# A change to a kernel

A Trainium2 kernel in raw Bass. Each change is traced through the code before it is run; then its result is given, and at the end why.

## The inputs

From the reference program:

~~~python
kernel_name = 'mk_gnn_resnorm_d2_gnn_r8_0d7f06'
~~~

The reference program's inputs, by name, type and shape:

~~~text
x: float32 [12500, 128]
src: int32 [212500]
dst: int32 [212500]
edge_attr_128: float32 [212500, 128]
L0_gnn_WQ: float32 [128, 128]
L0_gnn_WK: float32 [128, 128]
L0_gnn_WV: float32 [128, 128]
L0_gnn_WE: float32 [128, 128]
L0_gnn_bn_gamma: float32 [128]
L0_gnn_bn_beta: float32 [128]
L1_gnn_W: float32 [128, 128]
L1_gnn_att_src: float32 [128]
L1_gnn_att_dst: float32 [128]
L1_gnn_bias_gat: float32 [128]
L1_gnn_W1: float32 [128, 128]
L1_gnn_b1: float32 [128]
L1_gnn_g1: float32 [128]
L1_gnn_be1: float32 [128]
L1_gnn_W2: float32 [128, 128]
L1_gnn_b2: float32 [128]
L1_gnn_g2: float32 [128]
L1_gnn_be2: float32 [128]
~~~

## The kernel

This version passes the check below. Parts that the changes do not touch are left out, as marked.

~~~python
from contextlib import ExitStack
import concourse.bass as bass
from concourse import mybir
F32 = mybir.dt.float32
I32 = mybir.dt.int32
ALU = mybir.AluOpType
ACT = mybir.ActivationFunctionType
AX = mybir.AxisListType.X
P = 128
D = 128
H = 8
DH = D // H
N = 12500
E = 212500
G = 512
NG = -(-N // G)
NP = NG * G
T = G // P
CE = 512
K = CE // P
U = 4
NC = -(-(-(-E // CE)) // U) * U
CR = 104
CJ = NC // CR
W = 64
SG = N // NG
ROW1 = 132
LAST = E - (NC - 1) * CE
# ... lines 29 to 34 stand in the diff
CLIP = 5.0
assert NG * SG == N and CR * CJ == NC and LAST % K == 0 and NG % 2 == 1
WQ, WK, WV, WE, W1G, WM1, WM2 = range(7)
(GAMMA0, BETA0, ASRC, ADST, BGAT, B1, G1, BE1, B2, G2, BE2) = range(11)
class Steps:
    def __init__(self, eng, sem, start=0):
        self.eng, self.sem, self.start, self.n = eng, sem, start, 0
    def ordered(self, ins):
        self.n += 1
        ins.then_inc(self.sem, 1)
# ... lines 45 to 50 stand in the diff
        body(turn * 2 + 1, 1)
    body(NG - 1, 0)
def over_chunks(eng, body, last):
    with eng.Fori(0, last // U - 1) as turn:
        for u in range(U):
            body(turn * U + u, u, False)
    for u in range(U):
        body(last - U + u, u, True)
def at(i, n):
    return bass.ds(i * n, n)
# ... lines 61 to 63 left out
def before(i, slot, each, slots):
    return (i - slot) * (each // slots)
def landed(i, slot, each, slots):
    return before(i, slot, each, slots) + each
# ... lines 68 to 95 left out
def prologue(nc, m, dst_rows, dst_cols, weights, vectors):
    with ExitStack() as ctx:
        sem = lambda name: ctx.enter_context(nc.semaphore(name))
# ... lines 99 to 157 left out
def project(nc, m, x):
    with ExitStack() as ctx:
        sem = lambda name: ctx.enter_context(nc.semaphore(name))
# ... lines 161 to 163 left out
        stored = [sem(f"qkv_stored{s}") for s in range(2)]
        turned, copied, kept = sem("x_turned"), sem("xt_copied"), sem("xt_kept")
        projected, q_out, kv_out = sem("projected"), sem("q_out"), sem("kv_out")
        xn = sb("xn", [P, 2, T, D])
        xt = sb("xt", [P, 2, G])
        q = sb("q", [P, 2, T, D])
        kv = sb("kv", [P, 2, T, 2 * D])
        ps_xt = ps("ps_xt", [P, 2, G])
        ps_qkv = ps("ps_qkv", [P, T, G])
        xg = x.rearrange("(g k p) d -> g p k d", k=T, p=P)
        qg = m["q_table"].rearrange("(g k p) d -> g p k d", k=T, p=P)
        kvg = m["kv_table"].rearrange("(g k p) d -> g p k d", k=T, p=P)
        wqkv = m["w"][:, WQ:WV + 1, :].rearrange("p a d -> p (a d)")
# ... lines 177 to 210 stand in the diff
            over_groups(pe, body)
        @block.scalar
# ... lines 213 to 222 stand in the diff
        def _(dve):
# ... lines 224 to 231 stand in the diff
    with ExitStack() as ctx:
        sem = lambda name: ctx.enter_context(nc.semaphore(name))
        sb = lambda name, shape, dt=F32: ctx.enter_context(nc.sbuf_tensor(name, shape, dt))
        ps = lambda name, shape: ctx.enter_context(nc.psum_tensor(name, shape, F32))
        passed = sem("passed0")
        src_in = [sem(f"src_in{u}") for u in range(U)]
        edge_in = [sem(f"edge_in{u}") for u in range(U)]
        kv_in = [sem(f"kv_in{u}") for u in range(U)]
        hot_ready, turned, copied = sem("hot_ready"), sem("edges_turned"), sem("edges_copied")
        spread, gated, scored = sem("spread"), sem("gated"), sem("scored")
        weighed, valued, summed, added = sem("weighed"), sem("valued"), sem("summed"), sem("added")
# ... lines 243 to 252 left out
        pex = sb("pex", [P, 2, K, D])
        ps_eat = ps("ps_eat", [P, CE])
        ps_hott = ps("ps_hott", [P, CE])
        ps_eh = ps("ps_eh", [P, 2, K, D])
        ps_q = ps("ps_q", [P, 2, K, D])
        ps_sum = ps("ps_sum", [P, 2, CE])
        src_c = src.rearrange("(c p k) -> c p k", p=P, k=K)
        ea_c = edges[0:(NC - 1) * CE].rearrange("(c p k) d -> c p (k d)", p=P, k=K)
        ea_last = edges[(NC - 1) * CE:E].rearrange("(p k) d -> p (k d)", k=K)
        block = ctx.enter_context(nc.Block())
# ... lines 263 to 268 stand in the diff
                if last:
                    sp.dma_start(ea[0:LAST // K, u].rearrange("p k d -> p (k d)"), ea_last).then_inc(edge_in[u], 16)
                else:
                    sp.dma_start(ea[:, u].rearrange("p k d -> p (k d)"),
                                 row(ea_c, c)).then_inc(edge_in[u], 16)
            def load_window(c, u):
                base = sp.value_load(m["base_row"][0:1, bass.ds(c, 1)], min_val=0, max_val=N - 1)
                sp.dma_start(qw[:, u], m["q_table"][bass.ds(base, W), :]).then_inc(edge_in[u], 16)
            for u in range(U):
                load_src(u, u)
            for u in range(U):
                load_edges(u, u)
                load_window(u, u)
# ... lines 282 to 288 stand in the diff
            over_chunks(sp, body, NC - U)
        @block.gpsimd
        def _(pool):
            def gather(c, u):
                pool.wait_ge(src_in[u], landed(c, u, 16, U))
                alone(pool, passed)
                for k in range(K):
                    nc.gpsimd.indirect_dma_start(
                        out=kv[:, u, k], out_offset=None, in_=m["kv_table"],
                        in_offset=bass.IndirectOffsetOnAxis(ap=idx[:, u, k:k + 1], axis=0)).then_inc(kv_in[u], 16)
# ... lines 299 to 305 stand in the diff
        def _(pe):
# ... lines 307 to 313 stand in the diff
                    mm = nc.tensor.transpose(ps_hott[0:W, at(k, P)], hot[:, u, k], m["ident"][:])
# ... lines 315 to 323 stand in the diff
                    mm = nc.tensor.matmul(ps_eh[:, b, k], eat[:, b, at(k, P)], m["w"][:, WE], start=True, stop=True)
                mm.then_inc(spread, 1)
            def sum_up(c, u):
                b = u % 2
                pe.wait_ge(valued, c + 1)
                for k in range(K):
                    nc.tensor.matmul(ps_sum[:, b, 0:W], kv[:, u, k, D:2 * D], hot[:, u, k], start=(k == 0), stop=(k == K - 1))
                for k in range(K):
                    mm = nc.tensor.matmul(ps_sum[:, b, W:2 * W], pex[:, b, k], hot[:, u, k],
                                          start=(k == 0), stop=(k == K - 1))
                mm.then_inc(summed, 1)
            turn(0, 0)
            turn(1, 1)
            spread_out(0, 0, True)
            def body(c, u, peeled):
                if not (peeled and c + 2 >= NC):
                    turn(c + 2, (u + 2) % U)
                if not (peeled and c + 1 >= NC):
                    spread_out(c + 1, (u + 1) % U)
                sum_up(c, u)
            over_chunks(pe, body, NC)
        @block.scalar
        def _(act):
            def copy_out(c, u, first=False):
# ... lines 348 to 361 stand in the diff
            copy_out(1, 1, True)
            weigh(0, 0, True)
            def body(c, u, peeled):
                if not (peeled and c + 2 >= NC):
                    copy_out(c + 2, (u + 2) % U)
                if not (peeled and c + 1 >= NC):
                    weigh(c + 1, (u + 1) % U)
            over_chunks(act, body, NC)
        @block.vector
        def _(dve):
            def one_hot(c, u):
                nc.vector.tensor_tensor(hot[:, u],
                                        m["dst_local"][:, bass.ds(c, 1), :].rearrange("p a k -> p (a k)")
                                        .unsqueeze(2).to_broadcast([P, K, W]),
                                        m["iota"][:].unsqueeze(1).to_broadcast([P, K, W]),
                                        ALU.is_equal).then_inc(hot_ready, 1)
# ... lines 378 to 390 stand in the diff
                nc.vector.tensor_scalar(score[:, b], score[:, b], CLIP, -CLIP, ALU.min, ALU.max).then_inc(scored, 1)
            def value(c, u):
                b = u % 2
                dve.wait_ge(weighed, c + 1)
                values = kv[:, u, :, D:2 * D]
                nc.vector.tensor_tensor(values, values, pex[:, b], ALU.mult).then_inc(valued, 1)
            def add_up(c, u):
# ... lines 398 to 405 stand in the diff
            nc.vector.memset(acc[:, 1], 0.0).then_inc(clear, 1)
            dve.wait_ge(clear, 2)
            one_hot(0, 0)
            one_hot(1, 1)
            attend(0, 0)
            value(0, 0)
            def body(c, u, peeled):
                if not (peeled and c + 2 >= NC):
                    one_hot(c + 2, (u + 2) % U)
                if not (peeled and c + 1 >= NC):
# ... lines 416 to 436 left out
def nodes0(nc, m):
    with ExitStack() as ctx:
        sem = lambda name: ctx.enter_context(nc.semaphore(name))
# ... lines 440 to 445 left out
        hn_ready, y_ready, y_turned = sem("hn_ready"), sem("y_ready"), sem("y_turned")
        ln_step, ln_ready, x1_ready = sem("ln_step"), sem("ln_ready"), sem("x1_ready")
        x1_turned, x1t_ready, multiplied = sem("x1_turned"), sem("x1t_ready"), sem("multiplied")
        row_ready, logit_read = sem("row_ready"), sem("logit_read")
        taken, kept = sem("taken"), sem("max_kept")
        x1t_out = [sem(f"x1t_out{s}") for s in range(2)]
        row_out = [sem(f"row_out{s}") for s in range(2)]
        acc, vec, w = m["acc"], m["vec"], m["w"]
        stats = sb("bn_slices", [P, NG, 6])
# ... lines 455 to 466 left out
        xl = sb("xl", [P, 2, T, ROW1])
        ad = sb("ad", [1, 2, G])
        logit = sb("logit", [P, G])
        ps_y = ps("ps_y", [P, T, D])
        ps_x1t = ps("ps_x1t", [P, G])
        ps_xl = ps("ps_xl", [P, T, 2 * D])
        ps_xlt = ps("ps_xlt", [P, G])
        ps_logit = ps("ps_logit", [P, G])
        ps_ad = ps("ps_ad", [P, G])
        table = m["xl_table"].rearrange("(g k p) d -> g p k d", k=T, p=P)
# ... lines 477 to 492 stand in the diff
            nc.gpsimd.memset(acc[:, 1], 1.0).then_inc(ones_set, 1)
            pool.wait_ge(ones_set, 1)
        @block.tensor
        def _(pe):
            nc.tensor.transpose(ps_x1t[:, 0:D], w[:, W1G], m["ident"][:]).then_inc(wt_turned, 1)
            pe.wait_ge(wt_copied, 1)
# ... lines 499 to 505 stand in the diff
            def turn_x1(g):
                pe.wait_ge(x1_ready, g + 1)
                for k in range(T):
                    mm = nc.tensor.transpose(ps_x1t[:, at(k, P)], x1[:, k], m["ident"][:])
# ... lines 510 to 517 stand in the diff
                for k in range(T):
                    mm = nc.tensor.matmul(ps_xl[:, k, 0:ROW1], x1t[:, s, at(k, P)], waug[:], start=True, stop=True)
                mm.then_inc(multiplied, 1)
            turn_y(0, 0)
            def body(g, s, last=False):
                turn_x1(g)
                if not last:
                    turn_y(g + 1, 1 - s)
                multiply(g, s)
            with pe.Fori(0, NG // 2) as turn:
                body(turn * 2, 0)
                body(turn * 2 + 1, 1)
            body(NG - 1, 0, True)
        @block.scalar
        def _(act):
            act.wait_ge(wt_turned, 1)
            nc.scalar.copy(w1gt[:], ps_x1t[:, 0:D]).then_inc(wt_copied, 1)
            act.wait_ge(bn_var, 1)
            nc.scalar.activation(dev[:], mv[:, 1:2], ACT.Sqrt, bias=m["eps"][:]).then_inc(bn_dev, 1)
            act.wait_ge(scale_ready, 1)
            def deviation(g):
# ... lines 539 to 560 stand in the diff
            batch_norm(1, 1)
            deviation(0)
            layer_norm(0, 0)
            def body(g, s, last=False, last_but_one=False):
                keep_x1t(g, s)
                if not (last or last_but_one):
                    batch_norm(g + 2, s)
                if not last:
                    deviation(g + 1)
                rows_out(g, s)
                if not last:
                    layer_norm(g + 1, 1 - s)
            with act.Fori(0, (NG - 3) // 2) as turn:
                body(turn * 2, 0)
                body(turn * 2 + 1, 1)
            body(NG - 3, 0)
            body(NG - 2, 1, last_but_one=True)
            body(NG - 1, 0, last=True)
        @block.vector
        def _(dve):
            with dve.Fori(0, NG, 1) as g:
                do = Steps(dve, h_step, g * 5).ordered
                part = acc[:, 0, at(g, G)]
                weight = y[:, 0]
                do(nc.vector.tensor_scalar(weight, acc[:, 1, at(g, G)], ATTN_EPS, None, ALU.add))
                do(nc.vector.reciprocal(weight, weight))
                do(nc.vector.tensor_tensor(part, part, weight, ALU.mult))
                do(nc.vector.tensor_tensor(part, part, acc[:, 2, at(g, G)], ALU.add))
                do(nc.vector.bn_stats(stats[:, bass.ds(g, 1)].rearrange("p a s -> p (a s)"), acc[:, 0, at(g, SG)]))
            do = Steps(dve, h_step, NG * 5).ordered
            nc.vector.bn_aggr(mv[:], stats[:].rearrange("p g s -> p (g s)")).then_inc(bn_var, 1)
            dve.wait_ge(bn_dev, 1)
            batch_norm_scale(nc, do, mv[:], dev[:], scale[:], shift[:],
# ... lines 594 to 601 left out
            def add_x(g, s):
                dve.wait_ge(hn_ready, g + 1)
                nc.vector.tensor_tensor(y[:, s], hn[:, s], acc[:, 2, at(g, G)], ALU.add).then_inc(y_ready, 1)
            def moments(g):
                dve.wait_ge(y_turned, g + 1)
                layer_norm_moments(nc, Steps(dve, ln_step, g * 2).ordered, lambda: alone(dve, passed), ps_y, lst, lmv).then_inc(ln_var, 1)
            def statistics(g, s):
                dve.wait_ge(ln_dev, g + 1)
                layer_norm_scale(nc, Steps(dve, ln_step, g * 2 + 1).ordered, lmv, ldev[:], lsc[:, s],
                                 lsh[:, s]).then_inc(ln_ready, 1)
# ... lines 612 to 621 stand in the diff
            moments(0)
            statistics(0, 0)
            def body(g, s, last=False, last_but_one=False):
                if not (last or last_but_one):
                    add_x(g + 2, s)
                if not last:
                    moments(g + 1)
                take(g)
                if not last:
                    statistics(g + 1, 1 - s)
            with dve.Fori(0, (NG - 3) // 2) as turn:
                body(turn * 2, 0)
                body(turn * 2 + 1, 1)
# ... lines 635 to 641 stand in the diff
        sb = lambda name, shape, dt=F32: ctx.enter_context(nc.sbuf_tensor(name, shape, dt))
        ps = lambda name, shape: ctx.enter_context(nc.psum_tensor(name, shape, F32))
        passed, passed_pe = sem("passed1"), sem("passed1_pe")
        src_in = [sem(f"src1_in{u}") for u in range(U)]
        ad_in = [sem(f"ad_in{u}") for u in range(U)]
        xl_in = [sem(f"xl_in{u}") for u in range(U)]
        logit_step, largest, turned, column = sem("logit_step"), sem("largest"), sem("max_turned"), sem("max_column")
        spread, max_step, shifted = sem("max_spread"), sem("max_step"), sem("shifted")
        weighed, summed, rescaled, added, set_up = sem("weighed1"), sem("summed1"), sem("rescaled"), sem("added1"), sem("set_up")
        idx = sb("idx1", [P, U, K], I32)
# ... lines 652 to 657 left out
        col = sb("col", [W, 2])
        newm = sb("newm", [P, 2, W])
        drop = sb("drop", [P, 2, W])
        fade = sb("fade", [P, 2, W])
        pw = sb("pw", [P, 2, K, W])
        ps_top = ps("ps_top", [P, 2, G])
        ps_max = ps("ps_max", [P, 2, G])
        ps_sum = ps("ps_sum1", [P, 2, CE])
        src_c = src.rearrange("(c p k) -> c p k", p=P, k=K)
        block = ctx.enter_context(nc.Block())
# ... lines 668 to 673 stand in the diff
                base = sp.value_load(m["base_row"][0:1, bass.ds(c, 1)], min_val=0, max_val=N - 1)
                sp.dma_start(adw[:, u], m["ad_row"][bass.ds(base, W)].partition_broadcast(P)).then_inc(ad_in[u], 16)
            for u in range(U):
                load_src(u, u)
            for u in range(U):
                load_window(u, u)
            def body(c, u, peeled):
                sp.wait_ge(largest, c + 1)
                load_window(c + U, u)
                sp.wait_ge(xl_in[u], landed(c, u, 16 * K, U))
                load_src(c + U, u)
            over_chunks(sp, body, NC - U)
        @block.gpsimd
        def _(pool):
            def gather(c, u):
                pool.wait_ge(src_in[u], landed(c, u, 16, U))
                alone(pool, passed)
                for k in range(K):
                    nc.gpsimd.indirect_dma_start(
                        out=xg[:, u, k], out_offset=None, in_=m["xl_table"],
                        in_offset=bass.IndirectOffsetOnAxis(ap=idx[:, u, k:k + 1], axis=0)).then_inc(xl_in[u], 16)
# ... lines 695 to 701 stand in the diff
        def _(pe):
            def turn_top(c, u):
                pe.wait_ge(largest, c + 1)
                alone(pe, passed_pe)
                nc.tensor.transpose(ps_top[0:W, u % 2, 0:P], top[:, u % 2], m["ident"][:]).then_inc(turned, 1)
            def spread_max(c, u):
                pe.wait_ge(column, c + 1)
                nc.tensor.matmul(ps_max[:, u % 2, 0:W], col[:, u % 2:u % 2 + 1].to_broadcast([W, P]),
# ... lines 710 to 716 stand in the diff
                    mm = nc.tensor.matmul(ps_sum[:, b, W:2 * W], ones[:], pw[:, b, k], start=(k == 0), stop=(k == K - 1))
                mm.then_inc(summed, 1)
            turn_top(0, 0)
            spread_max(0, 0)
            turn_top(1, 1)
            def body(c, u, peeled):
                if not (peeled and c + 1 >= NC):
                    spread_max(c + 1, (u + 1) % U)
                sum_up(c, u)
                if not (peeled and c + 2 >= NC):
                    turn_top(c + 2, (u + 2) % U)
            over_chunks(pe, body, NC)
        @block.scalar
        def _(act):
            def weigh(c, u, first=False):
# ... lines 732 to 738 stand in the diff
            def body(c, u, peeled):
                if not (peeled and c + 1 >= NC):
                    weigh(c + 1, (u + 1) % U)
            over_chunks(act, body, NC)
        @block.vector
        def _(dve):
            nc.vector.memset(ones[:], 1.0).then_inc(set_up, 1)
            dve.wait_ge(set_up, 1)
            def logits(c, u, first=False):
                b = u % 2
                do = Steps(dve, logit_step, c * 4).ordered
                t = lg[:, b]
# ... lines 751 to 757 stand in the diff
                do(nc.vector.tensor_tensor(off[:], m["dst_local"][:, bass.ds(c, 1), :].rearrange("p a k -> p (a k)")
                                           .unsqueeze(2).to_broadcast([P, K, W]),
                                           m["iota"][:].unsqueeze(1).to_broadcast([P, K, W]), ALU.not_equal))
                do(nc.vector.scalar_tensor_tensor(t, off[:], MASKED, t, ALU.mult, ALU.add))
                nc.vector.tensor_reduce(top[:, b], t.rearrange("p k w -> p w k"), AX, ALU.max).then_inc(largest, 1)
            def max_column(c, u):
                b = u % 2
                dve.wait_ge(turned, c + 1)
                nc.vector.tensor_reduce(col[:, b:b + 1], ps_top[0:W, b, 0:P], AX, ALU.max).then_inc(column, 1)
            def shift(c, u):
                b = u % 2
                base = dve.value_load(m["base_row"][0:1, bass.ds(c, 1)], min_val=0, max_val=N - 1)
                running = acc[:, 2, bass.ds(base, W)]
                do = Steps(dve, max_step, c * 3).ordered
                dve.wait_ge(spread, c + 1)
                do(nc.vector.tensor_tensor(newm[:, b], running, ps_max[:, b, 0:W], ALU.max))
                do(nc.vector.tensor_tensor(drop[:, b], running, newm[:, b], ALU.subtract))
                do(nc.vector.tensor_tensor(running, running, newm[:, b], ALU.max))
                nc.vector.tensor_tensor(lg[:, b], lg[:, b], newm[:, b].unsqueeze(1).to_broadcast([P, K, W]),
                                        ALU.subtract).then_inc(shifted, 1)
            def add_up(c, u):
# ... lines 779 to 789 stand in the diff
            logits(0, 0, True)
            max_column(0, 0)
            shift(0, 0)
            logits(1, 1, True)
            def body(c, u, peeled):
                if not (peeled and c + 1 >= NC):
                    max_column(c + 1, (u + 1) % U)
                if not (peeled and c + 2 >= NC):
                    logits(c + 2, (u + 2) % U)
                if not (peeled and c + 1 >= NC):
# ... lines 800 to 802 left out
def nodes1(nc, m, out):
    with ExitStack() as ctx:
        sem = lambda name: ctx.enter_context(nc.semaphore(name))
# ... lines 806 to 810 left out
        lin = [sem("lin0"), sem("lin1")]
        lin_out = [sem("lin_out0"), sem("lin_out1")]
# ... lines 813 to 818 left out
        out_stored = [sem(f"out_stored{s}") for s in range(2)]
        h_ready, y_ready, y_turned = sem("h_ready1"), sem("y_ready1"), sem("y_turned1")
        ln_step, ln_ready, normed = sem("ln_step1"), sem("ln_ready1"), sem("normed1")
# ... lines 822 to 824 left out
        y = sb("y_b", [P, 2, G])
        xo = sb("xo", [P, 2, T, D])
        stats = sb("bn_slices1", [P, NG, 6])
        mv = sb("mv1", [P, 2, 2])
        scale, shift, dev = sb("scale1", [P, 2]), sb("shift1", [P, 2]), sb("dev1", [P, 2])
        lst, lmv = sb("lst1", [P, T, 6]), sb("lmv1", [P, T, 2])
        lsc, lsh, ldev = sb("lsc1", [P, 2, T]), sb("lsh1", [P, 2, T]), sb("ldev1", [P, T])
        ps_lin = ps("ps_lin", [P, 2, 512])
        ps_y = ps("ps_y1", [P, 2, T, D])
        out_g = out.rearrange("(g k p) d -> g p k d", k=T, p=P)
# ... lines 835 to 849 stand in the diff
                body(turn * 2 + 1, 1)
# ... lines 851 to 871 stand in the diff
            over_groups(pe, body)
# ... lines 873 to 879 stand in the diff
                act.wait_ge(bn_var, layer + 1)
                nc.scalar.activation(dev[:, layer:layer + 1], mv[:, layer, 1:2], ACT.Sqrt,
                                     bias=m["eps"][:]).then_inc(bn_dev, 1)
            over_groups(act, lambda g, s: bias_out(0, g, s))
# ... lines 884 to 890 stand in the diff
            over_groups(act, hidden)
# ... lines 892 to 905 stand in the diff
                last.then_inc(normed, 1)
            last_relu(0, 0)
            def body(g, s):
                last_relu(g + 1, 1 - s)
                normalise(g, s)
            with act.Fori(0, NG // 2) as turn:
                body(turn * 2, 0)
                body(turn * 2 + 1, 1)
            normalise(NG - 1, 0)
        @block.vector
        def _(dve):
            def divide(g, s):
                do = Steps(dve, div_step, g * 3).ordered
                part = o[:, s]
                do(nc.vector.tensor_scalar(part, acc[:, 1, at(g, SG)], SM_EPS, None, ALU.add))
                do(nc.vector.reciprocal(part, part))
# ... lines 922 to 928 stand in the diff
                dve.wait_ge(stat[layer], NG)
                nc.vector.bn_aggr(mv[:, layer], stats[:].rearrange("p g s -> p (g s)")).then_inc(bn_var, 1)
                dve.wait_ge(bn_dev, layer + 1)
                batch_norm_scale(nc, Steps(dve, bn_step, 3 * layer).ordered,
                                 mv[:, layer], dev[:, layer:layer + 1], scale[:, layer:layer + 1], shift[:, layer:layer + 1],
                                 vec[:, G1 + 3 * layer:G1 + 3 * layer + 1],
# ... lines 935 to 941 stand in the diff
                first(turn * 2, 0)
                first(turn * 2 + 1, 1)
            slice_stats(0, NG - 1)
            scales(0)
            over_groups(dve, lambda g, s: slice_stats(1, g))
            scales(1)
# ... lines 948 to 956 stand in the diff
                layer_norm_scale(nc, do, lmv, ldev[:], lsc[:, s], lsh[:, s]).then_inc(ln_ready, 1)
            over_groups(dve, body)
_WEIGHTS = ["L0_gnn_WQ", "L0_gnn_WK", "L0_gnn_WV", "L0_gnn_WE", "L1_gnn_W", "L1_gnn_W1", "L1_gnn_W2"]
_VECTORS = ["L0_gnn_bn_gamma", "L0_gnn_bn_beta", "L1_gnn_att_src", "L1_gnn_att_dst", "L1_gnn_bias_gat", "L1_gnn_b1",
            "L1_gnn_g1", "L1_gnn_be1", "L1_gnn_b2", "L1_gnn_g2", "L1_gnn_be2"]
def kernel(**inputs):
    import numpy as np
    import concourse.bacc as bacc
    from concourse.bass_utils import run_bass_kernel_spmd
# ... lines 966 to 983 left out
~~~

## The check

Each version is built for the chip and then run in the instruction-level simulator with its race detector on. The run must end, and the outputs must be finite and agree with the reference within bounds. A version can fail by a data race, a semaphore race, a deadlock, NaN or inf, wrong values, a read of memory that it has not written, or a refusal by the build. The simulator fills memory that was never written with NaN and refuses most reads of bytes that still belong to an earlier tile. The race detector takes semaphore waits and drains, with what follows from them, as order. Queue order serves between TensorE's matmuls and transposes, except in the row-tile case below; on another engine it does not order a compute instruction's write after an earlier compute instruction's read, whatever the distance. It also counts as data races, when nothing orders them, two engines on one PSUM bank and 32-partition quadrant, reads included; two matmuls from different row tiles of one tiling mode into one bank and quadrant; and two Pool instructions in which different Q7 cores both read or both write the same 16 partitions, the cores being counted from each operand's start partition. A wait on an engine's compute instruction covers its earlier compute instructions. Most reads of SBUF or PSUM bytes last written under another tensor's name are refused, padding included.

## Change 1, to the kernel above

~~~diff
--- before.py
+++ after.py
@@ -29,6 +29,8 @@
 FAR = 1.0e6
 MASKED = -1.0e30
 NORM_EPS = 1e-5
+LEAD = 1
+DMA_LEAD = 16
 ATTN_EPS = 1e-6
 SM_EPS = 1e-16
 SLOPE = 0.2
@@ -45,6 +47,11 @@
         self.eng.wait_ge(self.sem, self.start + self.n)
 def alone(eng, passed):
     eng.sem_inc(passed, 1)
+def lead(eng, counts, dma_counts):
+    for sem in counts:
+        eng.sem_inc(sem, LEAD)
+    for sem in dma_counts:
+        eng.sem_inc(sem, DMA_LEAD)
 def over_groups(eng, body):
     with eng.Fori(0, NG // 2) as turn:
         body(turn * 2, 0)
@@ -177,34 +184,35 @@
         block = ctx.enter_context(nc.Block())
         @block.sync
         def _(sp):
+            lead(sp, [kept, kv_out, q_out, projected], [*stored])
             for s in range(2):
                 sp.dma_start(xn[:, s], xg[s]).then_inc(x_in[s], 16)
             def body(g, s, ahead):
                 if ahead:
                     sp.wait_ge(turned, g + 1)
                     sp.dma_start(xn[:, s], row(xg, g + 2)).then_inc(x_in[s], 16)
-                sp.wait_ge(q_out, g + 1)
+                sp.wait_ge(q_out, g + 1 + LEAD)
                 sp.dma_start(row(qg, g), q[:, s]).then_inc(stored[s], 16)
-                sp.wait_ge(kv_out, g + 1)
+                sp.wait_ge(kv_out, g + 1 + LEAD)
                 sp.dma_start(row(kvg, g), kv[:, s]).then_inc(stored[s], 16)
             with sp.Fori(0, (NG - 3) // 2) as turn:
                 body(turn * 2, 0, True)
                 body(turn * 2 + 1, 1, True)
             for g in range(NG - 3, NG):
                 body(g, g % 2, g + 2 < NG)
-            sp.wait_ge(stored[0], 32 * (NG // 2 + 1))
-            sp.wait_ge(stored[1], 32 * (NG // 2))
+            sp.wait_ge(stored[0], 32 * (NG // 2 + 1) + DMA_LEAD)
+            sp.wait_ge(stored[1], 32 * (NG // 2) + DMA_LEAD)
         @block.tensor
         def _(pe):
             def body(g, s):
                 pe.wait_ge(x_in[s], landed(g, s, 16, 2))
-                pe.wait_ge(kept, g)
+                pe.wait_ge(kept, g + LEAD)
                 for k in range(T):
                     mm = nc.tensor.transpose(ps_xt[:, s, at(k, P)], xn[:, s, k], m["ident"][:])
                 mm.then_inc(turned, 1)
                 pe.wait_ge(copied, g + 1)
-                pe.wait_ge(kv_out, g)
-                pe.wait_ge(q_out, g)
+                pe.wait_ge(kv_out, g + LEAD)
+                pe.wait_ge(q_out, g + LEAD)
                 for k in range(T):
                     mm = nc.tensor.matmul(ps_qkv[:, k, 0:3 * D], xt[:, s, at(k, P)], wqkv, start=True, stop=True)
                 mm.then_inc(projected, 1)
@@ -213,10 +221,10 @@
         def _(act):
             def body(g, s):
                 act.wait_ge(turned, g + 1)
-                act.wait_ge(projected, g)
+                act.wait_ge(projected, g + LEAD)
                 nc.scalar.copy(xt[:, s], ps_xt[:, s]).then_inc(copied, 1)
-                act.wait_ge(projected, g + 1)
-                act.wait_ge(stored[s], before(g, s, 32, 2))
+                act.wait_ge(projected, g + 1 + LEAD)
+                act.wait_ge(stored[s], before(g, s, 32, 2) + DMA_LEAD)
                 nc.scalar.mul(q[:, s], ps_qkv[:, :, 0:D], DH ** -0.5).then_inc(q_out, 1)
             over_groups(act, body)
         @block.vector
@@ -224,8 +232,8 @@
             def body(g, s):
                 dve.wait_ge(copied, g + 1)
                 nc.vector.tensor_copy(m["acc"][:, 2, at(g, G)], ps_xt[:, s]).then_inc(kept, 1)
-                dve.wait_ge(q_out, g + 1)
-                dve.wait_ge(stored[s], before(g, s, 32, 2))
+                dve.wait_ge(q_out, g + 1 + LEAD)
+                dve.wait_ge(stored[s], before(g, s, 32, 2) + DMA_LEAD)
                 nc.vector.tensor_copy(kv[:, s], ps_qkv[:, :, D:3 * D]).then_inc(kv_out, 1)
             over_groups(dve, body)
 def edges0(nc, m, src, edges):
@@ -263,6 +271,7 @@
         acc = m["acc"]
         @block.sync
         def _(sp):
+            lead(sp, [copied, gated, spread, summed, added], [])
             def load_src(c, u):
                 sp.dma_start(idx[:, u], row(src_c, c)).then_inc(src_in[u], 16)
             def load_edges(c, u, last=False):
@@ -282,7 +291,7 @@
             def body(c, u, peeled):
                 sp.wait_ge(turned, c + 1)
                 load_edges(c + U, u, peeled and c + U == NC - 1)
-                sp.wait_ge(spread, c + 1)
+                sp.wait_ge(spread, c + 1 + LEAD)
                 load_window(c + U, u)
                 sp.wait_ge(kv_in[u], landed(c, u, 16 * K, U))
                 load_src(c + U, u)
@@ -299,7 +308,7 @@
             for u in range(U):
                 gather(u, u)
             def body(c, u, peeled):
-                pool.wait_ge(summed, c + 1)
+                pool.wait_ge(summed, c + 1 + LEAD)
                 gather(c + U, u)
             over_chunks(pool, body, NC - U)
         @block.tensor
@@ -307,7 +316,7 @@
             def turn(c, u):
                 pe.wait_ge(edge_in[u], landed(c, u, 32, U))
                 pe.wait_ge(hot_ready, c + 1)
-                pe.wait_ge(copied, c)
+                pe.wait_ge(copied, c + LEAD)
                 for k in range(K):
                     nc.tensor.transpose(ps_eat[:, at(k, P)], ea[:, u, k], m["ident"][:])
                 for k in range(K):
@@ -315,9 +324,9 @@
                 mm.then_inc(turned, 1)
             def spread_out(c, u, first=False):
                 b = u % 2
-                pe.wait_ge(copied, c + 1)
+                pe.wait_ge(copied, c + 1 + LEAD)
                 if not first:
-                    pe.wait_ge(gated, c - 1)
+                    pe.wait_ge(gated, c - 1 + LEAD)
                 for k in range(K):
                     nc.tensor.matmul(ps_q[:, b, k], hott[:, b, at(k, P)], qw[:, u], start=True, stop=True)
                 for k in range(K):
@@ -348,14 +357,14 @@
                 b = u % 2
                 act.wait_ge(turned, c + 1)
                 if not first:
-                    act.wait_ge(spread, c - 1)
+                    act.wait_ge(spread, c - 1 + LEAD)
                 nc.scalar.copy(eat[:, b], ps_eat[:])
                 nc.scalar.copy(hott[:, b], ps_hott[0:W, :]).then_inc(copied, 1)
             def weigh(c, u, first=False):
                 b = u % 2
                 act.wait_ge(scored, c + 1)
                 if not first:
-                    act.wait_ge(summed, c - 1)
+                    act.wait_ge(summed, c - 1 + LEAD)
                 nc.scalar.activation(pex[:, b].rearrange("p k (h d) -> p (k h) d", d=DH),
                                      score[:, b].unsqueeze(2).to_broadcast([P, K * H, DH]), ACT.Exp).then_inc(weighed, 1)
             copy_out(0, 0, True)
@@ -378,13 +387,13 @@
             def attend(c, u):
                 b = u % 2
                 flat = lambda v: v.rearrange("p k d -> p (k d)")
-                dve.wait_ge(spread, c + 1)
+                dve.wait_ge(spread, c + 1 + LEAD)
                 dve.wait_ge(kv_in[u], landed(c, u, 16 * K, U))
                 nc.vector.tensor_tensor(prod[:].rearrange("p (k d) -> p k d", d=D), ps_q[:, b],
                                         kv[:, u, :, 0:D], ALU.mult).then_inc(mult, 1)
                 dve.wait_ge(mult, c * 2 + 1)
                 nc.vector.tensor_tensor(prod[:], prod[:], flat(ps_eh[:, b]), ALU.mult).then_inc(gated, 1)
-                dve.wait_ge(gated, c + 1)
+                dve.wait_ge(gated, c + 1 + LEAD)
                 nc.vector.tensor_reduce(score[:, b], prod[:].rearrange("p (h d) -> p h d", d=DH), AX,
                                         ALU.add).then_inc(mult, 1)
                 dve.wait_ge(mult, c * 2 + 2)
@@ -398,8 +407,8 @@
                 b = u % 2
                 base = dve.value_load(m["base_row"][0:1, bass.ds(c, 1)], min_val=0, max_val=N - 1)
                 window = acc[:, 0:2, bass.ds(base, W)]
-                dve.wait_ge(summed, c + 1)
-                dve.wait_ge(added, c)
+                dve.wait_ge(summed, c + 1 + LEAD)
+                dve.wait_ge(added, c + LEAD)
                 nc.vector.tensor_tensor(window, window, ps_sum[:, b, 0:2 * W].rearrange("p (a w) -> p a w", w=W),
                                         ALU.add).then_inc(added, 1)
             nc.vector.memset(acc[:, 0], 0.0).then_inc(clear, 1)
@@ -477,16 +486,17 @@
         block = ctx.enter_context(nc.Block())
         @block.sync
         def _(sp):
+            lead(sp, [row_ready, taken, y_ready, x1_turned, kept], [*x1t_out, *row_out])
             def body(g, s):
                 sp.wait_ge(x1t_ready, g + 1)
                 sp.dma_start(m["x1t_table"][:, at(g, G)], x1t[:, s]).then_inc(x1t_out[s], 16)
-                sp.wait_ge(row_ready, g + 1)
+                sp.wait_ge(row_ready, g + 1 + LEAD)
                 sp.dma_start(row(table, g), xl[:, s]).then_inc(row_out[s], 16)
                 sp.dma_start(m["ad_row"][at(g, G)].unsqueeze(0), ad[:, s]).then_inc(row_out[s], 16)
             over_groups(sp, body)
             for s in range(2):
-                sp.wait_ge(x1t_out[s], 16 * ((NG + 1 - s) // 2))
-                sp.wait_ge(row_out[s], 32 * ((NG + 1 - s) // 2))
+                sp.wait_ge(x1t_out[s], 16 * ((NG + 1 - s) // 2) + DMA_LEAD)
+                sp.wait_ge(row_out[s], 32 * ((NG + 1 - s) // 2) + DMA_LEAD)
         @block.gpsimd
         def _(pool):
             pool.wait_ge(scale_ready, 1)
@@ -499,7 +509,7 @@
             nc.tensor.matmul(ps_ad[:, 0:2], w1gt[:], vec[:, ASRC:ADST + 1], start=True, stop=True).then_inc(wa_made, 1)
             pe.wait_ge(wa_ready, 1)
             def turn_y(g, s):
-                pe.wait_ge(y_ready, g + 1)
+                pe.wait_ge(y_ready, g + 1 + LEAD)
                 for k in range(T):
                     mm = nc.tensor.transpose(ps_y[:, k], y[:, s, at(k, P)], m["ident"][:])
                 mm.then_inc(y_turned, 1)
@@ -510,8 +520,8 @@
                 mm.then_inc(x1_turned, 1)
             def multiply(g, s):
                 pe.wait_ge(x1t_ready, g + 1)
-                pe.wait_ge(row_ready, g)
-                pe.wait_ge(taken, 2 * g)
+                pe.wait_ge(row_ready, g + LEAD)
+                pe.wait_ge(taken, 2 * g + LEAD)
                 nc.tensor.matmul(ps_xlt[:], w[:, W1G], x1t[:, s], start=True, stop=True)
                 nc.tensor.matmul(ps_logit[:], wa_both[:], x1t[:, s], start=True, stop=True)
                 nc.tensor.matmul(ps_ad[0:1, :], wa[:, 1:2], x1t[:, s], start=True, stop=True)
@@ -539,22 +549,22 @@
                 act.wait_ge(ln_var, g + 1)
                 nc.scalar.activation(ldev[:], lmv[:, :, 1], ACT.Sqrt, bias=m["eps"][:]).then_inc(ln_dev, 1)
             def batch_norm(g, s):
-                act.wait_ge(y_ready, g - 1)
+                act.wait_ge(y_ready, g - 1 + LEAD)
                 nc.scalar.activation(hn[:, s], acc[:, 0, at(g, G)], ACT.Identity, bias=shift[:], scale=scale[:]).then_inc(hn_ready, 1)
             def layer_norm(g, s):
                 act.wait_ge(ln_ready, g + 1)
-                act.wait_ge(x1_turned, g)
+                act.wait_ge(x1_turned, g + LEAD)
                 for k in range(T):
                     last = nc.scalar.activation(x1[:, k], ps_y[:, k], ACT.Identity, bias=lsh[:, s, k:k + 1],
                                                 scale=lsc[:, s, k:k + 1])
                 last.then_inc(x1_ready, 1)
             def keep_x1t(g, s):
-                act.wait_ge(x1_turned, g + 1)
-                act.wait_ge(x1t_out[s], before(g, s, 16, 2))
+                act.wait_ge(x1_turned, g + 1 + LEAD)
+                act.wait_ge(x1t_out[s], before(g, s, 16, 2) + DMA_LEAD)
                 nc.scalar.copy(x1t[:, s], ps_x1t[:]).then_inc(x1t_ready, 1)
             def rows_out(g, s):
                 act.wait_ge(multiplied, g + 1)
-                act.wait_ge(row_out[s], before(g, s, 32, 2))
+                act.wait_ge(row_out[s], before(g, s, 32, 2) + DMA_LEAD)
                 nc.scalar.copy(xl[:, s], ps_xl[:, :, 0:ROW1])
                 nc.scalar.copy(ad[:, s], ps_ad[0:1, :]).then_inc(row_ready, 1)
             nc.scalar.activation(hn[:, 0], acc[:, 0, 0:G], ACT.Identity, bias=shift[:], scale=scale[:]).then_inc(hn_ready, 1)
@@ -612,10 +622,10 @@
             def take(g):
                 dve.wait_ge(multiplied, g + 1)
                 dve.wait_ge(hn_ready, g + 1)
-                dve.wait_ge(kept, g)
+                dve.wait_ge(kept, g + LEAD)
                 nc.vector.tensor_copy(acc[:, 0, at(g, G)], ps_xlt[:]).then_inc(taken, 1)
                 nc.vector.tensor_copy(logit[:], ps_logit[:]).then_inc(taken, 1)
-                dve.wait_ge(taken, 2 * g + 2)
+                dve.wait_ge(taken, 2 * g + 2 + LEAD)
                 nc.vector.scalar_tensor_tensor(acc[:, 2, at(g, G)], logit[:], SLOPE, logit[:], ALU.mult, ALU.max).then_inc(kept, 1)
             add_x(0, 0)
             add_x(1, 1)
@@ -635,7 +645,7 @@
             body(NG - 3, 0)
             body(NG - 2, 1, last_but_one=True)
             body(NG - 1, 0, last=True)
-            dve.wait_ge(kept, NG)
+            dve.wait_ge(kept, NG + LEAD)
 def edges1(nc, m, src):
     with ExitStack() as ctx:
         sem = lambda name: ctx.enter_context(nc.semaphore(name))
@@ -668,6 +678,7 @@
         acc = m["acc"]
         @block.sync
         def _(sp):
+            lead(sp, [summed, weighed], [])
             def load_src(c, u):
                 sp.dma_start(idx[:, u], row(src_c, c)).then_inc(src_in[u], 16)
             def load_window(c, u):
@@ -695,7 +706,7 @@
             for u in range(U):
                 gather(u, u)
             def body(c, u, peeled):
-                pool.wait_ge(summed, c + 1)
+                pool.wait_ge(summed, c + 1 + LEAD)
                 gather(c + U, u)
             over_chunks(pool, body, NC - U)
         @block.tensor
@@ -710,7 +721,7 @@
                                  m["ident"][0:W, 0:W], start=True, stop=True).then_inc(spread, 1)
             def sum_up(c, u):
                 b = u % 2
-                pe.wait_ge(weighed, c + 1)
+                pe.wait_ge(weighed, c + 1 + LEAD)
                 for k in range(K):
                     nc.tensor.matmul(ps_sum[:, b, 0:W], xg[:, u, k, 0:D], pw[:, b, k], start=(k == 0), stop=(k == K - 1))
                 for k in range(K):
@@ -732,7 +743,7 @@
                 b = u % 2
                 act.wait_ge(shifted, c + 1)
                 if not first:
-                    act.wait_ge(summed, c - 1)
+                    act.wait_ge(summed, c - 1 + LEAD)
                 nc.scalar.activation(fade[:, b], drop[:, b], ACT.Exp)
                 nc.scalar.activation(pw[:, b], lg[:, b], ACT.Exp).then_inc(weighed, 1)
             weigh(0, 0, True)
@@ -751,7 +762,7 @@
                 dve.wait_ge(ad_in[u], landed(c, u, 16, U))
                 dve.wait_ge(xl_in[u], landed(c, u, 16 * K, U))
                 if not first:
-                    dve.wait_ge(weighed, c - 1)
+                    dve.wait_ge(weighed, c - 1 + LEAD)
                 do(nc.vector.tensor_tensor(t, xg[:, u, :, D:D + 1].to_broadcast([P, K, W]),
                                            adw[:, u].unsqueeze(1).to_broadcast([P, K, W]), ALU.add))
                 do(nc.vector.scalar_tensor_tensor(t, t, SLOPE, t, ALU.mult, ALU.max))
@@ -779,11 +790,11 @@
                 b = u % 2
                 base = dve.value_load(m["base_row"][0:1, bass.ds(c, 1)], min_val=0, max_val=N - 1)
                 window = acc[:, 0:2, bass.ds(base, W)]
-                dve.wait_ge(weighed, c + 1)
+                dve.wait_ge(weighed, c + 1 + LEAD)
                 nc.vector.tensor_tensor(window, window, fade[:, b].unsqueeze(1).to_broadcast([P, 2, W]),
                                         ALU.mult).then_inc(rescaled, 1)
                 dve.wait_ge(rescaled, c + 1)
-                dve.wait_ge(summed, c + 1)
+                dve.wait_ge(summed, c + 1 + LEAD)
                 nc.vector.tensor_tensor(window, window, ps_sum[:, b, 0:2 * W].rearrange("p (a w) -> p a w", w=W),
                                         ALU.add).then_inc(added, 1)
                 dve.wait_ge(added, c + 1)
@@ -835,15 +846,16 @@
         block = ctx.enter_context(nc.Block())
         @block.sync
         def _(sp):
+            lead(sp, [*lin_out, normed, *lin, y_ready, y_turned], [*out_stored])
             def load(g, s):
                 sp.dma_start(x1t[:, s], m["x1t_table"][:, at(g, G)]).then_inc(x1_in[s], 16)
             load(0, 0)
             load(1, 1)
             def body(g, s, ahead=True):
                 if ahead:
-                    sp.wait_ge(y_ready, g + 1)
+                    sp.wait_ge(y_ready, g + 1 + LEAD)
                     load(g + 2, s)
-                sp.wait_ge(normed, g + 1)
+                sp.wait_ge(normed, g + 1 + LEAD)
                 sp.dma_start(row(out_g, g), xo[:, s]).then_inc(out_stored[s], 16)
             with sp.Fori(0, (NG - 3) // 2) as turn:
                 body(turn * 2, 0)
@@ -851,21 +863,21 @@
             for g in range(NG - 3, NG):
                 body(g, g % 2, g + 2 < NG)
             for s in range(2):
-                sp.wait_ge(out_stored[s], 16 * ((NG + 1 - s) // 2))
+                sp.wait_ge(out_stored[s], 16 * ((NG + 1 - s) // 2) + DMA_LEAD)
         @block.tensor
         def _(pe):
             def linear(layer):
                 def body(g, s):
                     pe.wait_ge(o_ready if layer == 0 else relu_ready, g + 1)
-                    pe.wait_ge(lin_out[layer], g)
+                    pe.wait_ge(lin_out[layer], g + LEAD)
                     nc.tensor.matmul(ps_lin[:, s, 0:SG], w[:, WM1 + layer], (o if layer == 0 else r)[:, s, 0:SG],
                                      start=True, stop=True).then_inc(lin[layer], 1)
                 over_groups(pe, body)
             linear(0)
             linear(1)
             def body(g, s):
-                pe.wait_ge(y_ready, g + 1)
-                pe.wait_ge(normed, g)
+                pe.wait_ge(y_ready, g + 1 + LEAD)
+                pe.wait_ge(normed, g + LEAD)
                 for k in range(T):
                     mm = nc.tensor.transpose(ps_y[:, s, k], y[:, s, at(k, P)], m["ident"][:])
                 mm.then_inc(y_turned, 1)
@@ -873,7 +885,7 @@
         @block.scalar
         def _(act):
             def bias_out(layer, g, s):
-                act.wait_ge(lin[layer], g + 1)
+                act.wait_ge(lin[layer], g + 1 + LEAD)
                 nc.scalar.activation(acc[:, layer, at(g, SG)], ps_lin[:, s, 0:SG], ACT.Identity,
                                      bias=vec[:, B1 + 3 * layer:B1 + 3 * layer + 1]).then_inc(lin_out[layer], 1)
             def bn_deviation(layer):
@@ -884,7 +896,7 @@
             bn_deviation(0)
             act.wait_ge(scaled[0], 1)
             def hidden(g, s):
-                act.wait_ge(lin[1], g)
+                act.wait_ge(lin[1], g + LEAD)
                 nc.scalar.activation(r[:, s, 0:SG], acc[:, 0, at(g, SG)], ACT.Relu, bias=shift[:, 0:1],
                                      scale=scale[:, 0:1]).then_inc(relu_ready, 1)
                 bias_out(1, g, s)
@@ -892,14 +904,14 @@
             bn_deviation(1)
             act.wait_ge(scaled[1], 1)
             def last_relu(g, s):
-                act.wait_ge(y_ready, g)
+                act.wait_ge(y_ready, g + LEAD)
                 nc.scalar.activation(r[:, s], acc[:, 1, at(g, G)], ACT.Relu, bias=shift[:, 1:2],
                                      scale=scale[:, 1:2]).then_inc(h_ready, 1)
             def normalise(g, s):
                 act.wait_ge(ln_var, g + 1)
                 nc.scalar.activation(ldev[:], lmv[:, :, 1], ACT.Sqrt, bias=m["eps"][:]).then_inc(ln_dev, 1)
                 act.wait_ge(ln_ready, g + 1)
-                act.wait_ge(out_stored[s], before(g, s, 16, 2))
+                act.wait_ge(out_stored[s], before(g, s, 16, 2) + DMA_LEAD)
                 for k in range(T):
                     last = nc.scalar.activation(xo[:, s, k], ps_y[:, s, k], ACT.Identity, bias=lsh[:, s, k:k + 1],
                                                 scale=lsc[:, s, k:k + 1])
@@ -922,7 +934,7 @@
                 do(nc.vector.tensor_tensor(part, acc[:, 0, at(g, SG)], part, ALU.mult))
                 nc.vector.tensor_scalar(part, part, vec[:, BGAT:BGAT + 1], None, ALU.add).then_inc(o_ready, 1)
             def slice_stats(layer, g):
-                dve.wait_ge(lin_out[layer], g + 1)
+                dve.wait_ge(lin_out[layer], g + 1 + LEAD)
                 nc.vector.bn_stats(stats[:, bass.ds(g, 1)].rearrange("p a s -> p (a s)"),
                                    acc[:, layer, at(g, SG)]).then_inc(stat[layer], 1)
             def scales(layer):
@@ -935,7 +947,7 @@
                                  vec[:, BE1 + 3 * layer:BE1 + 3 * layer + 1]).then_inc(scaled[layer], 1)
             divide(0, 0)
             def first(g, s):
-                dve.wait_ge(lin[0], g)
+                dve.wait_ge(lin[0], g + LEAD)
                 divide(g + 1, 1 - s)
                 slice_stats(0, g)
             with dve.Fori(0, NG // 2) as turn:
@@ -948,9 +960,9 @@
             def body(g, s):
                 dve.wait_ge(h_ready, g + 1)
                 dve.wait_ge(x1_in[s], landed(g, s, 16, 2))
-                dve.wait_ge(y_turned, g)
+                dve.wait_ge(y_turned, g + LEAD)
                 nc.vector.scalar_tensor_tensor(y[:, s], x1t[:, s], 2.0, r[:, s], ALU.mult, ALU.add).then_inc(y_ready, 1)
-                dve.wait_ge(y_turned, g + 1)
+                dve.wait_ge(y_turned, g + 1 + LEAD)
                 do = Steps(dve, ln_step, g * 2).ordered
                 layer_norm_moments(nc, do, lambda: alone(dve, passed), ps_y[:, s], lst, lmv).then_inc(ln_var, 1)
                 dve.wait_ge(ln_dev, g + 1)
~~~

### Trace

1. The hunks, in order:
- Constants: `LEAD = 1` and `DMA_LEAD = 16`.
- `lead(eng, counts, dma_counts)`: plain `sem_inc` calls by one engine.
- `project`: SP leads `kept, kv_out, q_out, projected, stored[0..1]`; every wait on them is raised.
- `edges0`: SP leads `copied, gated, spread, summed, added`; waits raised on SP, Pool, PE, ACT and DVE.
- `nodes0`: SP leads `row_ready, taken, y_ready, x1_turned, kept, x1t_out, row_out`; waits raised.
- `edges1`: SP leads `summed, weighed`; waits raised.
- `nodes1`: SP leads `lin_out, normed, lin, y_ready, y_turned, out_stored`; waits raised.
- No buffer, bank, shape or index changes.

2. `project`, arithmetic. PE at g=0: `pe.wait_ge(kept, g + LEAD)` needs 1. DVE's first `kept` increment follows `copied`, which follows `turned`, which follows that same PE wait. So the 1 can only be SP's. At g=1 the wait needs 2, which is SP's 1 plus DVE's copy 0. At g=24 (NG = 25) it needs 25, which is 1 + 24. The final waits are 32·13 + 16 = 432 for `stored[0]` and 32·12 + 16 = 400 for `stored[1]`. The groups per slot are 13 and 12, with two DMAs of 16 each, so both counts agree.

3. `project`, question: can a compute increment run beside SP's on the same semaphore?
- `projected`: ACT needs `projected >= 0 + LEAD` before `copied`, and PE raises `projected` only after `copied`. SP's increment is first.
- `q_out` and `kv_out`: PE waits for both at 1 before the matmul that raises `projected`, and ACT needs `projected >= 2` before raising `q_out`. DVE raises `kv_out` only after `q_out >= 2`.
- `stored[s]`: ACT waits for 16 before the first `q_out` of that slot, and the store DMA waits for that `q_out`.
Each first producer waits on the lead itself or on something behind it. This closes here.

4. `project`, the DMA sems. The Trainium skill advises a DMA semaphore that is dedicated and 0 at first DMA use. `stored[s]` stands at 16 when the first store goes out. Thresholds still count whole multiples of 16, so the value arithmetic holds. Whether the builder objects to the mix is not shown, and nothing rests on it.

5. `edges0`. `copied` at turn(0) needs 1, at turn(1) needs 2, and spread_out(0) needs 2: SP's 1 plus copy_out(0). spread_out(1) needs `gated >= 0 + 1`, which DVE's attend(0) could also meet. Is SP's increment ordered before that? PE's `turn` waits on `edge_in[u]`, from DMAs that SP issues after all its `sem_inc` calls. copy_out follows `turned`, attend follows `spread`, and sum_up and add_up come later still. Every producer of a led semaphore is therefore behind a wait on something SP did after its leads. The `gated` wait is already met by SP's increment when PE reaches it, so it adds no order, and it needed none before either (`gated >= 0`). The later waits match: at c=2 `spread >= 2` means lead plus spread_out(0), the same event as the old `spread >= 1`. This closes.

6. `edges1`. SP leads `summed, weighed` before `load_src` and `load_window`. `logits` waits on `ad_in` and `xl_in`, and `weigh` follows `shifted`, so the first ACT and PE increments come behind SP's loads. weigh(2) needs `summed >= 2`, lead plus sum_up(0). Closed.

7. `nodes0`, `y_ready`. SP runs `lead(sp, [row_ready, taken, y_ready, x1_turned, kept], ...)`. What holds DVE's first increment back? DVE runs its `Fori(0, NG, 1)` loop, then `bn_aggr`, then `add_x(0, 0)`: `dve.wait_ge(hn_ready, g + 1)` and then `.then_inc(y_ready, 1)`. `hn_ready` reaches 1 from ACT's unconditional `nc.scalar.activation(hn[:, 0], ...)`, which follows `scale_ready` and `bn_dev`. None of these is something SP raises; SP in this block raises only the led semaphores and `x1t_out`/`row_out`. The left-out lines 594 to 601 are DVE's own, and the whole SP stream is printed. So SP's increment of `y_ready` and DVE's from add_x(0) have no order between them.

8. The waits that meet this. ACT `batch_norm(1, 1)`: `act.wait_ge(y_ready, g - 1 + LEAD)` needs 1. Either SP's lead or DVE's add_x(0) makes 1, and both are possible. PE `turn_y(0, 0)`: needs 2, made either by lead + add_x(0), or by add_x(0) + add_x(1) with SP late. add_x(1) needs `hn_ready >= 2` from batch_norm(1), which can itself pass on add_x(0) alone, so the second combination is reachable without SP.

9. Does it hurt the data? For turn_y(0) both combinations contain add_x(0), so `y[:, 0]` is written. In general a late lead only delays a wait, so values and progress stay right. The fault is one of the semaphore itself: one wait, two unordered increments that can meet it.

10. Rest of `nodes0`. `x1_turned`: layer_norm(0) needs 1 before `x1_ready`, and PE's first increment follows that, so it is ordered. `row_ready` and `taken`: PE's `multiply(0)` waits for both at 1 before `multiplied`, which gates their producers. `kept`: DVE waits for 1 before its own increment. `x1t_out` and `row_out`: keep_x1t and rows_out wait for 16 before the DMAs can be released. Only `y_ready` lacks the guard.

11. `nodes1`, `lin[0]`. PE waits `lin_out[0] >= 1`, and SP raises `lin_out` before `lin`. That orders PE's matmul 0 after SP's `lin_out` increment but not after the `lin` one. DVE's `dve.wait_ge(lin[0], g + LEAD)` at g=0 needs 1, from SP or from matmul 0. The same fault appears a second time. `y_ready` and `y_turned` there: DVE waits `y_turned >= 1`, which SP raises after `y_ready`, so those are ordered.

12. Weighing. No data hazard, deadlock or wrong threshold was found; the arithmetic is consistent throughout. `project` and `edges0` are ordered by their own waits. The first unguarded spot is `y_ready` in `nodes0`, where SP's lead and DVE's add_x(0) can each satisfy ACT's wait for 1. It exists on every schedule as a missing order, and `lin[0]` repeats it. The forecast is a report of a semaphore race in `nodes0`.

Verdict before the run: it fails with a semaphore race (chance of passing: 9 in 100).

### Result

The version failed with a semaphore race.

~~~text
SemaphoreRace: DVE (I-1904) increments semaphore 157:y_ready from 1 to 2 and is not ordered after Activation (I-1704)'s wait for it >= 1, which can be met by SP (I-1542) (incremented it to 1) and also by this update: on hardware the wait may pass after either.
~~~

## Trying a fix

Step 7 found it: I-1904 is DVE's add_x(0, 0), I-1542 SP's lead of y_ready, I-1704 batch_norm(1, 1)'s wait for 1. DVE must wait for the lead before its first increment; likewise PE before its first lin[0], by step 11. Waiting there keeps every lead.

~~~diff
--- before.py
+++ after.py
@@ -628,4 +628,5 @@
                 dve.wait_ge(taken, 2 * g + 2 + LEAD)
                 nc.vector.scalar_tensor_tensor(acc[:, 2, at(g, G)], logit[:], SLOPE, logit[:], ALU.mult, ALU.max).then_inc(kept, 1)
+            dve.wait_ge(y_ready, LEAD)
             add_x(0, 0)
             add_x(1, 1)
@@ -874,4 +875,5 @@
                                      start=True, stop=True).then_inc(lin[layer], 1)
                 over_groups(pe, body)
+            pe.wait_ge(lin[0], LEAD)
             linear(0)
             linear(1)
~~~

Each added wait can be met only by SP's lead, since the waiting engine alone makes the later increments. DVE's and PE's first increments then come after the one that ACT's and DVE's waits for 1 count. SP leads before any wait of its own, so no deadlock arises, and no threshold changes. The remaining risk is another unordered lead in nodes1 or edges1 that the first report hid; the printed waits show none. Chance of passing: 91 in 100.

The patched version passed the check.

The pass confirms that waiting for SP's lead before `add_x(0, 0)` cures the missing order on `y_ready`; the patched version was not run on a chip. No run tested the `lin[0]` hunk alone, so its need rests on step 11. Every lead and raised threshold stays. DVE's first add now waits for SP's lead of `y_ready`. PE's first `linear(0)` matmul, which already waited for SP's lead of `lin_out[0]`, now also waits for that of `lin[0]`. No other place to mend shows in the printed code.

## Why change 1 failed

An increment that a wait for at least a count did not count is safe if it comes after the wait, or after the increments that the wait counted. The message's last clause rests on this rule. Before the change, `act.wait_ge(y_ready, g - 1)` at g = 1 asked for 0 and SP did not raise `y_ready`.

By the printed code only the checker objects to the missing order on `y_ready`: `batch_norm(1, 1)` needs no add, and a late lead only delays other waits.

The trace in hindsight. The forecast was right. Step 7 decided it: it followed DVE from its first loop to `add_x(0, 0)` and found no wait on anything SP raises; step 8 then named the wait that the message reports. Recounted, 432 and 400 in step 2, 2 for `turn_y(0, 0)` and 2 for `weigh(2)` hold.

Step 11's second fault, `lin[0]`, is not in the message, which reports `y_ready` alone. The patched version mends both places, so its pass does not show what the check would say of `lin[0]` alone.

On step 4's doubt: in the patched version SP still leads `stored`, `x1t_out`, `row_out` and `out_stored` by `DMA_LEAD` before their first DMA, so the check accepts such a start. The Trainium skill says that a DMA semaphore must be 0 there, and the pass settles nothing for a chip. Step 7 passes over left-out lines 594 to 601, and says that they are DVE's own.

To carry over. When a change starts a semaphore above zero with an increment from another engine, check for each one that the usual producer's first increment waits, directly or through a chain, on that starting increment. Where it does not, an increment that a wait did not count is still safe if it comes after that wait, or after the increments that it counted. Correct thresholds alone do not give that order.
